# A change to a kernel

A Trainium2 kernel in raw Bass. Each change is traced through the code before it is run; then its result is given, and at the end why.

## The inputs

From the reference program:

~~~python
kernel_name = 'mk_gnn_preln_d4_gnn_r32_8cfa77'
~~~

The reference program's inputs, by name, type and shape:

~~~text
x: float32 [3125, 48]
src: int32 [103125]
dst: int32 [103125]
edge_attr_40: float32 [103125, 40]
edge_type_8: int32 [103125]
edge_weight: float32 [103125]
edge_weight1: float32 [103125, 1]
node_type_119: int32 [3125]
node_vec: float32 [3125]
L0_gnn_W_self1: float32 [48, 48]
L0_gnn_W_neigh1: float32 [48, 48]
L0_gnn_b1: float32 [48]
L0_gnn_W_self2: float32 [48, 48]
L0_gnn_W_neigh2: float32 [48, 48]
L0_gnn_b2: float32 [48]
L1_gnn_weight1: float32 [8, 48, 48]
L1_gnn_weight2: float32 [8, 48, 48]
L1_gnn_bias1: float32 [48]
L1_gnn_bias2: float32 [48]
L2_gnn_W1: float32 [48, 40]
L2_gnn_b1: float32 [48]
L2_gnn_W2: float32 [48, 48]
L2_gnn_b2: float32 [48]
L2_gnn_emb: float32 [119, 32]
L2_gnn_adaptW: float32 [32, 32]
L2_gnn_gamma: float32 [48]
L2_gnn_beta: float32 [48]
~~~

## The kernel

This version passes the check below. Parts that the changes do not touch are left out, as marked.

~~~python
from contextlib import ExitStack
import concourse.bass as bass
from concourse import mybir
P = 128
ALU = mybir.AluOpType
ACT = mybir.ActivationFunctionType
AX_X = mybir.AxisListType.X
F32 = mybir.dt.float32
BF16 = mybir.dt.bfloat16
I32 = mybir.dt.int32
N = 3125
E = 103125
F = 48
ATTR = 40
RELS = 8
GDIM = 32
KINDS = 119
TILES = -(-N // P)
LAST = N - (TILES - 1) * P
NODES = TILES * P
U = 8
GROUP = P * U
PAIRS = -(-E // (2 * GROUP))
GROUPS = 2 * PAIRS
CHUNKS = GROUPS * U
FULL = E // GROUP
TAIL = E - FULL * GROUP
TAIL_P, TAIL_U = divmod(TAIL, U)
BUCKETS = TILES + 1
TURNS = -(-(-(-E // P) + TILES) // 16)
SLOTS = TURNS * 16
PAD_CHUNKS = -(-(CHUNKS * P - E) // P)
ROW1 = SLOTS + PAD_CHUNKS
ROW2 = SLOTS + -(-(SLOTS * P - E) // P)
SLOT_COLS = -(-SLOTS // P)
SRC, REL, LANE_D, WEIGHT, CUT, TILE_S, LANE_S = range(7)
META = 8
EDGE = F + META
MSG = 52
W0 = 96
H = 4
G = 4
BUCKET_COLS = 64
CUTOFF = 6.0
EPS = 1e-5
BIG = 1e38
# ... lines 47 to 53 stand in the diff
    def done(self, ins):
        self.n += 1
        ins.then_inc(self.sem, 1)
        self.eng.wait_ge(self.sem, self.start + self.n)
class Phase(ExitStack):
    def __init__(self, nc):
        super().__init__()
        self.nc, self.sems = nc, []
    def semaphore(self, name):
        self.sems.append(self.nc.alloc_semaphore(name))
        return self.sems[-1]
    def __exit__(self, *error):
        self.nc.clear_and_free_semaphores(self.sems)
        self.nc.all_engine_barrier()
        return super().__exit__(*error)
def bc(ap, n):
    return ap.unsqueeze(len(ap.shape)).broadcast_to(list(ap.shape) + [n])
# ... lines 71 to 74 left out
def row_of(vector):
    return vector.rearrange("(a f) -> a f", a=1)
# ... lines 77 to 80 left out
def layernorm_relu(dve, act, s, x, h, tmp, stat, steps, ln_var, ln_std, turn, relu=True):
    if act is not None:
        act.wait_ge(ln_var, turn)
# ... lines 84 to 89 left out
    dve.tensor_reduce(stat[:, 1, :], tmp, AX_X, ALU.add).then_inc(ln_var, 1)
    dve.wait_ge(ln_std, turn)
# ... lines 92 to 97 left out
def setup_phase(nc, s, d):
    with Phase(nc) as ctx:
# ... lines 100 to 116 left out
        adapt = sb("adapt", [GDIM, GDIM])
# ... lines 118 to 121 left out
        q_ps = ctx.enter_context(nc.psum_tensor("q_ps", [P, 512], F32))
# ... lines 123 to 138 left out
        s_q = sem("s_q")
        s_qc = sem("s_qc")
        s_pq = sem("s_pq")
        s_h = sem("s_h")
        s_out = sem("s_out")
        flat = lambda t: t[:, :, :].rearrange("p g u -> p (g u)")
        with nc.Block() as block:
            @block.sync
            def _(sp):
                sp.wait_ge(s_blank, 1)
                sp.dma_start(s.x[:, 0:TILES - 1, :], node_rows(d.x, 0, P, 0, TILES - 1)).then_inc(s_x, 16)
                sp.dma_start(s.x[0:LAST, TILES - 1, :], d.x[(TILES - 1) * P:N, :]).then_inc(s_x, 16)
                for dram, tile in ((d.dst, dst_i), (d.src, src_i), (d.edge_type_8, typ_i), (d.edge_weight, dist), (d.edge_weight1, w1)):
                    v = dram if len(dram.shape) == 1 else dram.rearrange("e a -> (e a)")
                    cut = FULL * GROUP + TAIL_P * U
                    sp.dma_start(tile[:, 0:FULL, :], v[0:FULL * GROUP].rearrange("(g p u) -> p g u", p=P, u=U)).then_inc(s_edges, 16)
# ... lines 155 to 257 left out
class Ranks:
# ... lines 259 to 266 left out
        self.rows = sb("rank_rows", [P, width], I32)
# ... lines 268 to 282 left out
    def count_bucket(self, dve, s, key, t, steps):
        steps.done(dve.tensor_scalar(self.match[:, :], key, s.iota[:, bass.ds(t, 1)], None, ALU.is_equal))
        steps.done(dve.tensor_reduce(self.count[:, bass.ds(t, 1)], self.match[:, :], AX_X, ALU.add))
# ... lines 286 to 304 left out
    def place_bucket(self, dve, s, key, t, steps):
        match, cum, term, pos = self.match, self.cum, self.term, self.pos
        steps.done(dve.tensor_scalar(match[:, :], key, s.iota[:, bass.ds(t, 1)], None, ALU.is_equal))
        steps.done(dve.tensor_tensor_scan(cum[:, :], match[:, :], self.none[:, :], 0.0, ALU.add, ALU.add))
        steps.done(dve.scalar_tensor_tensor(term[:, :], cum[:, :], self.base[:, bass.ds(t, 1)], match[:, :], ALU.add, ALU.mult))
        steps.done(dve.tensor_tensor(pos[:, :], pos[:, :], term[:, :], ALU.add))
    def finish(self, dve, steps):
        cell, rows = self.cell, self.rows
# ... lines 313 to 319 left out
def rank_phase(nc, s, d, ranks):
    with Phase(nc) as ctx:
        s_step = ctx.semaphore("rank1_step")
# ... lines 323 to 325 left out
        s_out = ctx.semaphore("rank1_out")
# ... lines 327 to 330 left out
        with nc.Block() as block:
            @block.vector
            def _(dve):
                steps = Steps(dve, s_step)
                ranks.clear(dve, steps)
                at = steps.n
# ... lines 337 to 342 left out
                at = steps.n
# ... lines 344 to 368 left out
def sort_phase(nc, s, d, rows):
    with Phase(nc) as ctx:
# ... lines 371 to 381 left out
        edge = [sb(f"edge_{h}", [P, U, EDGE]) for h in range(2)]
        at = [sb(f"at_{h}", [P, U], I32) for h in range(2)]
# ... lines 384 to 392 left out
        s_turned = sem("sort_turned")
# ... lines 394 to 396 left out
        s_gate = sem("sort_gate")
        s_gated = sem("sort_gated")
        s_staged = [sem(f"sort_staged{h}") for h in range(2)]
        s_go = sem("sort_go")
        s_pe_go = sem("sort_pe_go")
        s_sent = [sem(f"sort_sent{h}") for h in range(2)]
        with nc.Block() as block:
            @block.sync
            def _(sp):
# ... lines 406 to 408 left out
                sp.dma_start(b2[:, :], row_of(d.L2_gnn_b2).broadcast_to([P, F])).then_inc(s_w, 16)
                sp.sem_inc(s_turned, 1)
                sp.sem_inc(s_turned, 1)
                with sp.Fori(0, PAIRS - 1) as i:
                    for h in range(2):
                        sp.wait_ge(s_turned, i * 2 + (h + 1))
                        sp.dma_start(attr[h][:, :, :], d.edge_attr_40[bass.ds(i * (2 * GROUP) + h * GROUP, GROUP), :].rearrange(
                            "(p u) f -> p u f", u=U)).then_inc(s_attr[h], 16)
                cut = FULL * GROUP + TAIL_P * U
                for h in range(2):
                    sp.wait_ge(s_turned, 2 * (PAIRS - 1) + h + 1)
                    ins = sp.dma_start(attr[h][:, :, :].rearrange("p u f -> p (u f)"), d.zeros.rearrange("(p a) -> p a", p=P))
                    if h == 0:
                        ins.then_inc(s_zero, 16)
                        sp.wait_ge(s_zero, 16)
                        sp.dma_start(attr[0][0:TAIL_P, :, :], d.edge_attr_40[FULL * GROUP:cut, :].rearrange("(p u) f -> p u f", u=U)).then_inc(s_tail, 16)
# ... lines 425 to 428 left out
            def _(pe):
                pe.wait_ge(s_w, 64)
                pe.transpose(tr_ps[0:ATTR, 0:F], w1_raw[:, :], s.ident[0:F, 0:F])
                pe.transpose(tr_ps[0:F, F:2 * F], w2_raw[:, :], s.ident[0:F, 0:F]).then_inc(s_wt, 1)
                pe.wait_ge(s_wc, 2)
                with pe.Fori(0, PAIRS) as i:
                    for h in range(2):
# ... lines 436 to 438 left out
                        pe.sem_inc(s_pe_go, 1)
                        for u in range(U):
                            last = pe.transpose(tr_ps[0:ATTR, u * P:(u + 1) * P], attr[h][:, u, :], s.ident[:, :])
                        last.then_inc(s_turned, 1)
                        pe.wait_ge(s_attr_t, g + 2)
                        pe.wait_ge(s_act, g + 1)
                        pe.sem_inc(s_pe_go, 1)
                        for c in range(0, U * P, 512):
                            last = pe.matmul(z_ps[0:F, c:c + 512], w1_t[:, :], attr_t[:, c:c + 512], start=True, stop=True)
                        last.then_inc(s_z, 1)
                        pe.wait_ge(s_act, g + 2)
                        pe.wait_ge(s_gated, g + 1)
                        pe.sem_inc(s_pe_go, 1)
                        for u in range(U):
                            last = pe.matmul(g_ps[:, u, 0:F], act_t[:, u * P:(u + 1) * P], w2_t[:, :], start=True, stop=True)
                        last.then_inc(s_gate, 1)
            @block.scalar
            def _(act):
                act.sem_inc(s_attr_t, 1)
                act.sem_inc(s_act, 1)
                act.sem_inc(s_gate, 1)
                act.wait_ge(s_wt, 1)
                act.copy(w1_t[:, :], tr_ps[0:ATTR, 0:F]).then_inc(s_wc, 1)
                act.copy(w2_t[:, :], tr_ps[0:F, F:2 * F]).then_inc(s_wc, 1)
                act.sem_inc(s_z, 1)
# ... lines 464 to 478 stand in the diff
                dve.wait_ge(s_w, 64)
                with dve.Fori(0, PAIRS) as i:
                    for h in range(2):
                        g = i * 2 + h
                        dve.wait_ge(s_sent[h], i * (16 * U) + 16)
                        dve.wait_ge(s_gate, g + 2)
                        dve.tensor_tensor(edge[h][:, :, 0:F], g_ps[:, :, 0:F], mid(b2[:, :], U), ALU.add).then_inc(s_gated, 1)
            @block.gpsimd
            def _(pool):
                for h in range(2):
                    pool.dma_start(edge[h][:, 0, :], d.zeros.rearrange("(p a) -> p a", p=P)[:, 0:EDGE]).then_inc(s_sent[h], 16)
                with pool.Fori(0, PAIRS) as i:
                    for h in range(2):
                        pool.wait_ge(s_staged[h], i * 2 + 2)
                        pool.sem_inc(s_go, 1)
                        pool.wait_ge(s_gated, i * 2 + (h + 2))
                        pool.sem_inc(s_go, 1)
                        for u in range(U):
                            pool.indirect_dma_start(d.sorted1, bass.IndirectOffsetOnAxis(ap=at[h][:, u:u + 1], axis=0),
                                                    edge[h][:, u, :], None).then_inc(s_sent[h], 16)
                for h in range(2):
                    pool.wait_ge(s_sent[h], PAIRS * 16 * U + 16)
def reload_phase(nc, s, d, ranks2):
    with Phase(nc) as ctx:
        s_in = ctx.semaphore("reload_in")
        s_step = ctx.semaphore("reload_step")
        with nc.Block() as block:
            @block.sync
            def _(sp):
                sp.dma_start(s.edge[:, :, :], d.sorted1.rearrange("(p k) w -> p k w", p=P)[:, 0:SLOTS, F:EDGE]).then_inc(s_in, 16)
            @block.vector
            def _(dve):
                ranks2.clear(dve, Steps(dve, s_step))
                dve.memset(s.edge_top[:, :], 0.0)
                dve.tensor_copy(s.chunk_tile[:, :], s.chunk_tile_i[:, :])
                dve.wait_ge(s_in, 16)
                dve.tensor_copy(s.lane_d[:, :], s.edge[:, :, LANE_D])
                dve.tensor_copy(s.weight[:, :], s.edge[:, :, WEIGHT])
                dve.tensor_copy(s.tile_s[:, :], s.edge[:, :, TILE_S])
def open_sums(pe, s, acc):
    for b in range(0, 32, 8):
        pe.matmul(acc[:, b:b + 8, :], s.zeros_b[:, 0:P], s.zeros_b[:, :], start=True, stop=False, skip_group_check=True)
def close_sums(dve, s, acc, used):
    for b in range(0, TILES, 8):
# ... lines 523 to 529 stand in the diff
    with Phase(nc) as ctx:
        sb = lambda n, shape, dt=F32: ctx.enter_context(nc.sbuf_tensor(f"{name}_{n}", shape, dt))
        ring = lambda n, shape, dt=F32: [sb(f"{n}{h}", shape, dt) for h in range(H)]
        sems = lambda n: [ctx.semaphore(f"{name}_{n}{h}") for h in range(H)]
        stage = ring("stage", [P, G], I32)
        rows = ring("rows", [P, G, width])
        scaled = ring("scaled", [P, G, width]) if weight is not None else rows
        onehot = ring("onehot", [P, G, P])
        masked = ring("masked", [P, G, P]) if find_max or edge_max else None
        line = sb("line", [P, SLOTS]) if join_max else None
        acc = ctx.enter_context(nc.psum_tensor(f"{name}_acc", [P, 32, 64], F32))
        if find_max or edge_max:
            side = [ctx.enter_context(nc.psum_tensor(f"{name}_side{h}", [P, G, P], F32)) for h in range(H)]
        if adapt:
            onehot_b = ring("onehot_b", [P, G, P], BF16)
# ... lines 545 to 551 stand in the diff
        s_go = ctx.semaphore(f"{name}_go")
        s_step = ctx.semaphore(f"{name}_step")
# ... lines 554 to 560 stand in the diff
                def _(sp):
# ... lines 562 to 576 stand in the diff
                    for h in range(H):
                        pool.wait_ge(s_staged[h], i + 1)
                        pool.sem_inc(s_go, 1)
                        for u in range(G):
                            pool.indirect_dma_start(rows[h][:, u, :], None, table,
# ... lines 582 to 671 stand in the diff
        sb = lambda n, shape, dt=F32: ctx.enter_context(nc.sbuf_tensor(f"send_{n}", shape, dt))
        ring = lambda n, shape, dt=F32: [sb(f"{n}{h}", shape, dt) for h in range(H)]
        sems = lambda n: [ctx.semaphore(f"send_{n}{h}") for h in range(H)]
        stage = ring("stage", [P, G], I32)
        gate = ring("gate", [P, G, F])
        msg = ring("msg", [P, G, MSG])
        onehot_b = ring("onehot_b", [P, G, P], BF16)
        turned = ring("turned", [P, G, P])
        coef = sb("coef", [P, SLOTS])
        turn_ps = [ctx.enter_context(nc.psum_tensor(f"send_turn{h}", [P, G, P], BF16)) for h in range(H)]
        h_ps = [ctx.enter_context(nc.psum_tensor(f"send_h{h}", [P, G, 64], F32)) for h in range(H)]
        s_gate, s_staged, s_narrow, s_turned, s_copied, s_h, s_mixed, s_msg, s_sent = (
# ... lines 684 to 690 stand in the diff
            def _(sp):
                for h in range(H):
                    sp.sem_inc(s_msg[h], 1)
# ... lines 694 to 710 stand in the diff
                    pool.dma_start(msg[h][:, :, :].rearrange("p g w -> p (g w)"),
                                   d.zeros.rearrange("(p a) -> p a", p=P)[:, 0:G * MSG]).then_inc(s_sent[h], 16)
                with pool.Fori(0, TURNS) as i:
                    for h in range(H):
                        pool.wait_ge(s_staged[h], i * 3 + 3)
                        pool.sem_inc(s_go, 1)
                        pool.wait_ge(s_msg[h], i + 2)
                        pool.sem_inc(s_go, 1)
                        for u in range(G):
                            pool.indirect_dma_start(d.sorted2, bass.IndirectOffsetOnAxis(ap=stage[h][:, u:u + 1], axis=0),
                                                    msg[h][:, u, :], None).then_inc(s_sent[h], 16)
                for h in range(H):
                    pool.wait_ge(s_sent[h], TURNS * 16 * G + 16)
            @block.vector
# ... lines 725 to 801 stand in the diff
        sb = lambda n, shape, dt=F32: ctx.enter_context(nc.sbuf_tensor(f"{layer}_{n}", shape, dt))
        sem = lambda n: ctx.semaphore(f"{layer}_{n}")
        both = sb("both", [P, TILES, 2 * F])
        w = sb("w", [2 * F, F])
        b = sb("b", [P, F])
        deg = sb("deg", [P, TILES])
        res = sb("res", [P, TILES, F])
        tmp = sb("tmp", [P, TILES, F])
        part = sb("part", [P, NG, 2 * F])
        part_t = sb("part_t", [2 * F, NG, P])
        t_ps = ctx.enter_context(nc.psum_tensor(f"{layer}_t", [P, 8, P], F32))
        o_ps = ctx.enter_context(nc.psum_tensor(f"{layer}_o", [P, NG, 64], F32))
        s_w = sem("s_w")
        s_step = sem("s_step")
        s_both = sem("s_both")
        s_part = sem("s_part")
# ... lines 818 to 823 left out
        s_h = sem("s_h")
# ... lines 825 to 829 left out
        with nc.Block() as block:
            @block.sync
            def _(sp):
                sp.dma_start(w[0:F, :], w_self).then_inc(s_w, 16)
                sp.dma_start(w[F:2 * F, :], w_neigh).then_inc(s_w, 16)
                sp.dma_start(b[:, :], row_of(bias).broadcast_to([P, F])).then_inc(s_w, 16)
                if first:
                    sp.wait_ge(s_h, 1)
                    put_table(sp, d.table, s.tab[:, :, 0:W0], W0, s_out)
                    sp.wait_ge(s_out, 16)
                else:
                    sp.dma_start(d.seg_max.rearrange("(t p) -> p t", p=P), s.seg_max[:, 0:TILES]).then_inc(s_out, 16)
                    sp.wait_ge(s_out, 16)
                    sp.dma_start(s.max_rows[:, :], row_of(d.seg_max).broadcast_to([P, NODES])).then_inc(s_back, 16)
                    sp.wait_ge(s_tile, 1)
                    sp.dma_start(d.chunk_tile2.rearrange("(j p) -> p j", p=P), ranks.tile_i[:, :]).then_inc(s_out, 16)
# ... lines 846 to 848 left out
            def _(act):
                act.wait_ge(s_both, 1)
                with act.Fori(0, NTURNS) as i:
                    act.copy(part[:, :, :], both[:, bass.ds(i * NG, NG), :]).then_inc(s_part, 1)
                    act.wait_ge(s_t, i + 1)
                    act.copy(part_t[:, :, :], t_ps[0:2 * F, 0:NG, :]).then_inc(s_tc, 1)
                    act.wait_ge(s_o, i + 1)
                    act.sem_inc(s_part, 1)
# ... lines 857 to 874 left out
            def _(dve):
                steps = Steps(dve, s_step)
                dve.sem_inc(s_res, 1)
# ... lines 878 to 880 left out
                dve.tensor_tensor(both[:, :, F:], s.agg[:, :, 0:F], bc(deg[:, :], F), ALU.mult).then_inc(s_both, 1)
# ... lines 882 to 885 left out
                with dve.Fori(0, NTURNS) as i:
                    dve.wait_ge(s_o, i + 1)
                    dve.tensor_tensor(res[:, bass.ds(i * NG, NG), :], o_ps[:, :, 0:F], mid(b[:, :], NG), ALU.add).then_inc(s_res, 1)
                dve.wait_ge(s_res, NTURNS + 1)
                if first:
                    dve.tensor_scalar(s.h[:, :, :], res[:, :, :], 0.0, None, ALU.max)
                    dve.tensor_scalar(s.tab[:, :, 0:F], res[:, :, :], 0.0, None, ALU.max).then_inc(s_h, 1)
# ... lines 893 to 981 left out
def join_phase(nc, s, d, name, stage, ranks=None):
    with Phase(nc) as ctx:
        sb = lambda n, shape, dt=F32: ctx.enter_context(nc.sbuf_tensor(f"{name}_{n}", shape, dt))
        sem = lambda n: ctx.semaphore(f"{name}_{n}")
        rows = sb("rows", [P, 2, F])
# ... lines 987 to 990 left out
        s_w, s_step, s_var, s_std, s_h, s_out, s_arg, s_exp = (
            sem(n) for n in ("s_w", "s_step", "s_var", "s_std", "s_h", "s_out", "s_arg", "s_exp"))
        vectors = {"relation": [d.L1_gnn_bias2], "gated": [d.L2_gnn_gamma, d.L2_gnn_beta], "softmax": []}[stage]
        with nc.Block() as block:
# ... lines 995 to 1020 left out
            def _(dve):
# ... lines 1022 to 1032 left out
                elif stage == "gated":
# ... lines 1034 to 1043 left out
                    dve.tensor_copy(s.tab[:, :, 0:F], s.h[:, :, :]).then_inc(s_h, 1)
                else:
# ... lines 1046 to 1053 left out
                    dve.tensor_tensor(y[:, :, :], s.x[:, :, :], tmp[:, :, :], ALU.add).then_inc(s_h, 1)
def build(nc, x, src, dst, edge_attr_40, edge_type_8, edge_weight, edge_weight1, node_type_119, node_vec, out,
# ... lines 1056 to 1087 left out
    with ExitStack() as ctx:
        ctx.enter_context(nc.allow_non_contiguous_dma(reason="one word per node or chunk"))
# ... lines 1090 to 1095 left out
        d.chunk_tile1 = dram("chunk_tile1", (SLOT_COLS * P,), I32)
        d.chunk_tile2 = dram("chunk_tile2", (SLOT_COLS * P,), I32)
        d.seg_max = dram("seg_max_rows", (NODES,))
        d.zeros = dram("zeros_rows", (P * U * ATTR,))
        s.x = sb("x", [P, TILES, F])
        s.h = sb("h", [P, TILES, F])
        s.agg = sb("agg", [P, TILES, F + 1])
        s.tab = sb("tab", [P, TILES, W0])
        s.stat = sb("stat", [P, 4, TILES])
        s.nvec = sb("nvec", [P, TILES])
        s.qnode = sb("qnode", [P, TILES, GDIM + 1])
        s.iota = sb("iota", [P, P])
        s.iota_b = sb("iota_b", [P, P], BF16)
        s.ident = sb("ident", [P, P])
        s.ident_b = sb("ident_b", [P, P], BF16)
        s.ones = sb("ones", [P, P])
        s.lower = sb("lower", [P, P])
        s.zeros = sb("zeros", [P, 512])
        s.zeros_b = sb("zeros_b", [P, 512], BF16)
        s.lane = sb("lane", [P, 1])
        s.eps = sb("eps", [P, 1])
        s.half_pi = sb("half_pi", [P, 1])
# ... lines 1118 to 1124 stand in the diff
            s.meta = ss("meta", [P, CHUNKS, META])
            s.tile_d = ss("tile_d", [P, CHUNKS])
            setup_phase(nc, s, d)
            with ExitStack() as ranking:
                rb = lambda n, shape, dt=F32: ranking.enter_context(nc.sbuf_tensor("d_" + n, shape, dt))
                ranks = Ranks(rb, ranking.enter_context(nc.psum_tensor("d_rank_ps", [P, 2, BUCKET_COLS], F32)), CHUNKS, ROW1)
                rank_phase(nc, s, d, ranks)
                sort_phase(nc, s, d, ranks.rows)
        s.edge = sb("edge", [P, SLOTS, META])
        s.lane_d = sb("lane_d", [P, SLOTS])
        s.tile_s = sb("tile_s", [P, SLOTS])
        s.weight = sb("weight", [P, SLOTS])
        s.chunk_tile = sb("chunk_tile", [P, SLOTS])
        s.top = sb("top", [P, SLOTS])
        s.edge_top = sb("edge_top", [P, SLOTS])
        s.adapt = sb("edge_adapt", [P, SLOTS])
        s.mult = sb("mult", [P, SLOTS])
        s.ex = sb("ex", [P, SLOTS])
        s.seg_max = sb("seg_max", [P, TURNS])
        s.max_rows = sb("max_rows", [P, NODES])
        ranks = Ranks(sb, None, SLOTS, ROW2)
        reload_phase(nc, s, d, ranks)
# ... lines 1147 to 1150 left out
        with nc.psum_tensor("s_rank_ps", [P, 2, BUCKET_COLS], F32) as ranks.ps:
# ... lines 1152 to 1179 left out
~~~

## The check

Each version is built for the chip and then run in the instruction-level simulator with its race detector on. The run must end, and the outputs must be finite and agree with the reference within bounds. A version can fail by a data race, a semaphore race, a deadlock, NaN or inf, wrong values, a read of memory that it has not written, or a refusal by the build. The simulator fills memory that was never written with NaN and refuses most reads of bytes that still belong to an earlier tile.

## Change 1, to the kernel above

~~~diff
--- before.py
+++ after.py
@@ -47,7 +47,7 @@
 NG = 5
 NTURNS = TILES // NG
 HALF_PI = 1.5707963267948966
-assert FULL == GROUPS - 2 and N % P and TILES % NG == 0 and E // P + TILES <= SLOTS and H * G == 16 and BUCKETS <= TURNS
+assert FULL == GROUPS - 2 and N % P and TILES % NG == 0 and E // P + TILES <= SLOTS and H * G == 16 and BUCKETS <= TURNS and TURNS % H == 0
 class Steps:
     def __init__(self, eng, sem, start=0):
         self.eng, self.sem, self.start, self.n = eng, sem, start, 0
@@ -464,15 +464,15 @@
                 with act.Fori(0, PAIRS) as i:
                     for h in range(2):
                         g = i * 2 + h
-                        act.wait_ge(s_sent[h], i * (16 * U) + 16)
-                        act.copy(edge[h][:, :, F:EDGE], s.meta[:, bass.ds(i * (2 * U) + h * U, U), :]).then_inc(s_staged[h], 1)
-                        act.copy(at[h][:, :], rows[:, bass.ds(i * (2 * U) + h * U, U)]).then_inc(s_staged[h], 1)
                         act.wait_ge(s_turned, g + 3)
                         act.wait_ge(s_z, g + 1)
                         act.copy(attr_t[:, :], tr_ps[0:ATTR, :]).then_inc(s_attr_t, 1)
                         act.wait_ge(s_z, g + 2)
                         act.wait_ge(s_gate, g + 1)
                         act.activation(act_t[:, :], z_ps[0:F, :], ACT.Silu, bias=b1[:, 0:1]).then_inc(s_act, 1)
+                        act.wait_ge(s_sent[h], i * (16 * U) + 16)
+                        act.copy(edge[h][:, :, F:EDGE], s.meta[:, bass.ds(i * (2 * U) + h * U, U), :]).then_inc(s_staged[h], 1)
+                        act.copy(at[h][:, :], rows[:, bass.ds(i * (2 * U) + h * U, U)]).then_inc(s_staged[h], 1)
             @block.vector
             def _(dve):
                 dve.sem_inc(s_gated, 1)
@@ -523,7 +523,7 @@
         n = min(8, TILES - b)
         dve.tensor_copy(s.agg[:, b:b + n, 0:used], acc[:, b:b + n, 0:used])
 def load_tiles(s, pe, chunk_tile, i):
-    pe.reg_load(s.tile_regs, row_of(chunk_tile[bass.ds(i * (H * G), H * G)]))
+    pe.reg_load(s.tile_regs, row_of(chunk_tile[bass.ds(i * (H * G), (H + 1) * G)]))
     return [pe.snap(r, min_val=0, max_val=TILES - 1) for r in s.tile_regs]
 def edge_pass(nc, s, d, name, table, width, used, index, weight=None, ranks=None,
               find_max=False, join_max=False, adapt=False, edge_max=False):
@@ -545,7 +545,7 @@
             turned = ring("turned", [P, G, P])
             prod = ring("prod", [P, G, GDIM])
             turn_ps = ctx.enter_context(nc.psum_tensor(f"{name}_turn", [P, H, G, P], BF16))
-            q_ps = ctx.enter_context(nc.psum_tensor(f"{name}_q", [P, H, G, 64], F32))
+            q_ps = ctx.enter_context(nc.psum_tensor(f"{name}_q", [P, 2, 8, 64], F32))
         s_staged, s_rows, s_scaled, s_onehot, s_added = sems("staged"), sems("rows"), sems("scaled"), sems("onehot"), sems("added")
         s_masked, s_side, s_side_read = sems("masked"), sems("side"), sems("side_read")
         s_narrow, s_turned, s_copied, s_q, s_q_read = sems("narrow"), sems("turned"), sems("copied"), sems("q"), sems("q_read")
@@ -554,7 +554,7 @@
         s_sum = ctx.semaphore(f"{name}_sum")
         s_fill = ctx.semaphore(f"{name}_fill")
         ready, per = (s_scaled, 1) if weight is not None else (s_rows, 16 * G)
-        at = lambda i, h: i * (H * G) + h * G
+        at = lambda i, ahead, h: i * (H * G) + (ahead * H + h) * G
         with nc.Block() as block:
             if find_max:
                 @block.sync
@@ -562,15 +562,29 @@
                     sp.wait_ge(s_fill, fill(sp, d.sorted2, s.sentinel2, s_fill))
             @block.scalar
             def _(act):
+                def stage_indices(i, ahead, h):
+                    act.copy(stage[h][:, :], index[:, bass.ds(at(i, ahead, h), G)]).then_inc(s_staged[h], 1)
+                def copy_turned(i, ahead, h):
+                    if adapt:
+                        act.wait_ge(s_turned[h], i + (ahead + 1))
+                        act.wait_ge(s_q[h], i + (ahead + 1))
+                        act.copy(turned[h][:, :, :], turn_ps[:, h, :, :]).then_inc(s_copied[h], 1)
+                def turn(i, last):
+                    for h in range(H):
+                        if not last or h < H - 1:
+                            copy_turned(i, (h + 1) // H, (h + 1) % H)
+                        if not last:
+                            act.wait_ge(s_added[h], i + 2)
+                            if adapt:
+                                act.wait_ge(s_q_read[h], i + 2)
+                            stage_indices(i, 1, h)
                 for h in range(H):
                     act.sem_inc(s_added[h], 1)
-                with act.Fori(0, TURNS) as i:
-                    for h in range(H):
-                        act.wait_ge(s_added[h], i + 1)
-                        act.copy(stage[h][:, :], index[:, bass.ds(at(i, h), G)]).then_inc(s_staged[h], 1)
-                        if adapt:
-                            act.wait_ge(s_turned[h], i + 1)
-                            act.copy(turned[h][:, :, :], turn_ps[:, h, :, :]).then_inc(s_copied[h], 1)
+                    stage_indices(0, 0, h)
+                copy_turned(0, 0, 0)
+                with act.Fori(0, TURNS - 1) as i:
+                    turn(i, False)
+                turn(TURNS - 1, True)
             @block.gpsimd
             def _(pool):
                 with pool.Fori(0, TURNS) as i:
@@ -582,90 +596,115 @@
                                                     bass.IndirectOffsetOnAxis(ap=stage[h][:, u:u + 1], axis=0)).then_inc(s_rows[h], 16)
             @block.vector
             def _(dve):
-                steps_per = (H if find_max or edge_max else 0) + (H if adapt else 0) + (5 if join_max else 0) + (4 if edge_max else 0)
-                with dve.Fori(0, TURNS) as i:
-                    turn = Steps(dve, s_step, i * steps_per)
+                steps_ahead = 1 if find_max or edge_max else 0
+                steps_turn = (steps_ahead + (1 if adapt else 0)) * H + (5 if join_max else 0) + (4 if edge_max else 0)
+                def before_rows(i, ahead, h, steps):
+                    k = at(i, ahead, h)
+                    dve.wait_ge(s_added[h], i + (ahead + 1))
+                    for u in range(G):
+                        last = dve.tensor_scalar(onehot[h][:, u, :], s.iota[:, :], s.lane_d[:, bass.ds(k + u, 1)], None, ALU.is_equal)
+                    last.then_inc(s_onehot[h], 1)
+                    if adapt:
+                        for u in range(G):
+                            last = dve.tensor_scalar(onehot_b[h][:, u, :], s.iota_b[:, :], s.lane_d[:, bass.ds(k + u, 1)], None, ALU.is_equal)
+                        last.then_inc(s_narrow[h], 1)
+                    if find_max:
+                        dve.wait_ge(s_onehot[h], i + (ahead + 1))
+                        steps.done(dve.tensor_scalar(masked[h][:, :, :], onehot[h][:, :, :], BIG, -BIG, ALU.mult, ALU.add))
+                        dve.tensor_tensor(masked[h][:, :, :], masked[h][:, :, :], bc(s.weight[:, bass.ds(k, G)], P),
+                                          ALU.add).then_inc(s_masked[h], 1)
+                        dve.wait_ge(s_side[h], i + (ahead + 1))
+                        dve.tensor_reduce(s.top[:, bass.ds(k, G)], side[h][:, :, :], AX_X, ALU.max).then_inc(s_side_read[h], 1)
+                    if edge_max:
+                        dve.wait_ge(s_side[h], i + (ahead + 1))
+                        dve.wait_ge(s_onehot[h], i + (ahead + 1))
+                        dve.tensor_tensor(masked[h][:, :, :], onehot[h][:, :, :], side[h][:, :, :], ALU.mult).then_inc(s_side_read[h], 1)
+                        dve.wait_ge(s_side_read[h], i + (ahead + 2))
+                        steps.done(dve.tensor_reduce(s.edge_top[:, bass.ds(k, G)], masked[h][:, :, :], AX_X, ALU.add))
+                def after_rows(i, h, steps):
+                    k = at(i, 0, h)
+                    if weight is not None:
+                        dve.wait_ge(s_rows[h], i * (16 * G) + 16 * G)
+                        dve.tensor_tensor(scaled[h][:, :, 0:used], rows[h][:, :, 0:used], bc(weight[:, bass.ds(k, G)], used),
+                                          ALU.mult).then_inc(s_scaled[h], 1)
+                    if adapt:
+                        dve.wait_ge(s_q[h], i + 2)
+                        dve.wait_ge(s_rows[h], i * (16 * G) + 16 * G)
+                        dve.tensor_copy(s.mult[:, bass.ds(k, G)], q_ps[:, h % 2, 0:G, GDIM])
+                        dve.tensor_tensor(prod[h][:, :, :], q_ps[:, h % 2, 0:G, 0:GDIM], rows[h][:, :, F + 1:F + 1 + GDIM], ALU.mult).then_inc(s_q_read[h], 1)
+                        dve.wait_ge(s_q_read[h], i + 2)
+                        steps.done(dve.tensor_reduce(s.adapt[:, bass.ds(k, G)], prod[h][:, :, :], AX_X, ALU.add))
+                def turn(i, last):
+                    steps = Steps(dve, s_step, i * steps_turn + steps_ahead)
                     for h in range(H):
-                        k = at(i, h)
-                        dve.wait_ge(s_added[h], i + 1)
-                        for u in range(G):
-                            last = dve.tensor_scalar(onehot[h][:, u, :], s.iota[:, :], s.lane_d[:, bass.ds(k + u, 1)], None, ALU.is_equal)
-                        last.then_inc(s_onehot[h], 1)
-                        if adapt:
-                            for u in range(G):
-                                last = dve.tensor_scalar(onehot_b[h][:, u, :], s.iota_b[:, :], s.lane_d[:, bass.ds(k + u, 1)], None, ALU.is_equal)
-                            last.then_inc(s_narrow[h], 1)
-                        if find_max:
-                            dve.wait_ge(s_onehot[h], i + 1)
-                            turn.done(dve.tensor_scalar(masked[h][:, :, :], onehot[h][:, :, :], BIG, -BIG, ALU.mult, ALU.add))
-                            dve.tensor_tensor(masked[h][:, :, :], masked[h][:, :, :], bc(s.weight[:, bass.ds(k, G)], P),
-                                              ALU.add).then_inc(s_masked[h], 1)
-                            dve.wait_ge(s_side[h], i + 1)
-                            dve.tensor_reduce(s.top[:, bass.ds(k, G)], side[h][:, :, :], AX_X, ALU.max).then_inc(s_side_read[h], 1)
-                        if edge_max:
-                            dve.wait_ge(s_side[h], i + 1)
-                            dve.wait_ge(s_onehot[h], i + 1)
-                            dve.tensor_tensor(masked[h][:, :, :], onehot[h][:, :, :], side[h][:, :, :], ALU.mult).then_inc(s_side_read[h], 1)
-                            dve.wait_ge(s_side_read[h], i + 2)
-                            turn.done(dve.tensor_reduce(s.edge_top[:, bass.ds(k, G)], masked[h][:, :, :], AX_X, ALU.add))
-                        if weight is not None:
-                            dve.wait_ge(s_rows[h], i * (16 * G) + 16 * G)
-                            dve.tensor_tensor(scaled[h][:, :, 0:used], rows[h][:, :, 0:used], bc(weight[:, bass.ds(k, G)], used),
-                                              ALU.mult).then_inc(s_scaled[h], 1)
-                        if adapt:
-                            dve.wait_ge(s_q[h], i + 1)
-                            dve.wait_ge(s_rows[h], i * (16 * G) + 16 * G)
-                            dve.tensor_copy(s.mult[:, bass.ds(k, G)], q_ps[:, h, :, GDIM])
-                            dve.tensor_tensor(prod[h][:, :, :], q_ps[:, h, :, 0:GDIM], rows[h][:, :, F + 1:F + 1 + GDIM], ALU.mult).then_inc(s_q_read[h], 1)
-                            dve.wait_ge(s_q_read[h], i + 1)
-                            turn.done(dve.tensor_reduce(s.adapt[:, bass.ds(k, G)], prod[h][:, :, :], AX_X, ALU.add))
+                        if not last or h < H - 1:
+                            before_rows(i, (h + 1) // H, (h + 1) % H, steps)
+                        after_rows(i, h, steps)
                     if join_max:
-                        turn.done(dve.tensor_scalar(line[:, :], s.chunk_tile[:, :], s.iota[:, bass.ds(i, 1)], -BIG, ALU.not_equal, ALU.mult))
-                        turn.done(dve.tensor_tensor(line[:, :], line[:, :], s.top[:, :], ALU.add))
-                        turn.done(dve.tensor_reduce(s.seg_max[:, bass.ds(i, 1)], line[:, :], AX_X, ALU.max))
-                        ranks.count_bucket(dve, s, s.tile_s[:, :], i, turn)
+                        steps.done(dve.tensor_scalar(line[:, :], s.chunk_tile[:, :], s.iota[:, bass.ds(i, 1)], -BIG, ALU.not_equal, ALU.mult))
+                        steps.done(dve.tensor_tensor(line[:, :], line[:, :], s.top[:, :], ALU.add))
+                        steps.done(dve.tensor_reduce(s.seg_max[:, bass.ds(i, 1)], line[:, :], AX_X, ALU.max))
+                        ranks.count_bucket(dve, s, s.tile_s[:, :], i, steps)
                     if edge_max:
-                        ranks.place_bucket(dve, s, s.tile_s[:, :], i, turn)
+                        ranks.place_bucket(dve, s, s.tile_s[:, :], i, steps)
+                if adapt:
+                    for h in range(H):
+                        dve.sem_inc(s_q_read[h], 1)
+                before_rows(0, 0, 0, Steps(dve, s_step))
+                with dve.Fori(0, TURNS - 1) as i:
+                    turn(i, False)
+                turn(TURNS - 1, True)
                 dve.wait_ge(s_sum, 1)
                 close_sums(dve, s, acc, used)
             @block.tensor
             def _(pe):
-                if find_max or edge_max:
-                    for h in range(H):
-                        pe.sem_inc(s_side_read[h], 1)
-                open_sums(pe, s, acc)
-                with pe.Fori(0, TURNS) as i:
+                def before_rows(i, ahead, h, tiles):
+                    if find_max:
+                        pe.wait_ge(s_masked[h], i + (ahead + 1))
+                        pe.wait_ge(s_side_read[h], i + (ahead + 1))
+                        for u in range(G):
+                            last = pe.transpose(side[h][:, u, :], masked[h][:, u, :], s.ident[:, :])
+                        last.then_inc(s_side[h], 1)
+                    if edge_max:
+                        pe.wait_ge(s_side_read[h], i + (ahead + 1))
+                        for u in range(G):
+                            last = pe.matmul(side[h][:, u, :], s.ident[:, :], s.max_rows[:, bass.ds(tiles[u] * P, P)],
+                                             start=True, stop=True)
+                        last.then_inc(s_side[h], 1)
+                    if adapt:
+                        pe.wait_ge(s_narrow[h], i + (ahead + 1))
+                        pe.wait_ge(s_copied[h], i + (ahead + 1))
+                        for u in range(G):
+                            last = pe.transpose(turn_ps[:, h, u, :], onehot_b[h][:, u, :], s.ident_b[:, :])
+                        last.then_inc(s_turned[h], 1)
+                        pe.wait_ge(s_copied[h], i + (ahead + 2))
+                        pe.wait_ge(s_q_read[(h + 2) % H], i + (ahead + h // 2 + 1))
+                        for u in range(G):
+                            last = pe.matmul(q_ps[:, h % 2, u, 0:GDIM + 1], turned[h][:, u, :], s.qnode[:, bass.ds(tiles[u], 1), :],
+                                             start=True, stop=True)
+                        last.then_inc(s_q[h], 1)
+                def turn(i, last_turn):
                     tiles = load_tiles(s, pe, d.chunk_tile1, i)
                     for h in range(H):
-                        if find_max:
-                            pe.wait_ge(s_masked[h], i + 1)
-                            pe.wait_ge(s_side_read[h], i + 1)
-                            for u in range(G):
-                                last = pe.transpose(side[h][:, u, :], masked[h][:, u, :], s.ident[:, :])
-                            last.then_inc(s_side[h], 1)
-                        if edge_max:
-                            pe.wait_ge(s_side_read[h], i + 1)
-                            for u in range(G):
-                                last = pe.matmul(side[h][:, u, :], s.ident[:, :], s.max_rows[:, bass.ds(tiles[h * G + u] * P, P)],
-                                                 start=True, stop=True)
-                            last.then_inc(s_side[h], 1)
-                        if adapt:
-                            pe.wait_ge(s_narrow[h], i + 1)
-                            for u in range(G):
-                                last = pe.transpose(turn_ps[:, h, u, :], onehot_b[h][:, u, :], s.ident_b[:, :])
-                            last.then_inc(s_turned[h], 1)
-                            pe.wait_ge(s_copied[h], i + 1)
-                            for u in range(G):
-                                last = pe.matmul(q_ps[:, h, u, 0:GDIM + 1], turned[h][:, u, :], s.qnode[:, bass.ds(tiles[h * G + u], 1), :],
-                                                 start=True, stop=True)
-                            last.then_inc(s_q[h], 1)
-                            pe.wait_ge(s_q_read[h], i + 1)
+                        if not last_turn or h < H - 1:
+                            before_rows(i, (h + 1) // H, (h + 1) % H, tiles[(h + 1) * G:(h + 2) * G])
                         pe.wait_ge(ready[h], i * per + per)
                         pe.wait_ge(s_onehot[h], i + 1)
                         for u in range(G):
                             last = pe.matmul(acc[:, bass.ds(tiles[h * G + u], 1), 0:used], onehot[h][:, u, :],
                                              scaled[h][:, u, 0:used], start=False, stop=False, skip_group_check=True)
                         last.then_inc(s_added[h], 1)
+                for h in range(H):
+                    if find_max or edge_max:
+                        pe.sem_inc(s_side_read[h], 1)
+                    if adapt:
+                        pe.sem_inc(s_q[h], 1)
+                        pe.sem_inc(s_copied[h], 1)
+                open_sums(pe, s, acc)
+                before_rows(0, 0, 0, load_tiles(s, pe, d.chunk_tile1, 0)[0:G])
+                with pe.Fori(0, TURNS - 1) as i:
+                    turn(i, False)
+                turn(TURNS - 1, True)
                 pe.drain().then_inc(s_sum, 1)
 def send_pass(nc, s, d, rows2):
     with Phase(nc) as ctx:
@@ -684,7 +723,7 @@
             sems(n) for n in ("gate", "staged", "narrow", "turned", "copied", "h", "mixed", "msg", "sent"))
         s_step = ctx.semaphore("send_step")
         s_go = ctx.semaphore("send_go")
-        at = lambda i, h: i * (H * G) + h * G
+        at = lambda i, ahead, h: i * (H * G) + (ahead * H + h) * G
         v = d.sorted1.rearrange("(p k) w -> p k w", p=P)
         with nc.Block() as block:
             @block.sync
@@ -694,17 +733,25 @@
                 with sp.Fori(0, TURNS) as i:
                     for h in range(H):
                         sp.wait_ge(s_msg[h], i + 1)
-                        sp.dma_start(gate[h][:, :, :], v[:, bass.ds(at(i, h), G), 0:F]).then_inc(s_gate[h], 16)
+                        sp.dma_start(gate[h][:, :, :], v[:, bass.ds(at(i, 0, h), G), 0:F]).then_inc(s_gate[h], 16)
             @block.scalar
             def _(act):
-                with act.Fori(0, TURNS) as i:
+                def copy_turned(i, ahead, h):
+                    act.wait_ge(s_turned[h], i + (ahead + 2))
+                    act.wait_ge(s_h[h], i + (ahead + 1))
+                    act.copy(turned[h][:, :, :], turn_ps[h][:, :, :]).then_inc(s_copied[h], 1)
+                def turn(i, last):
                     for h in range(H):
+                        if not last or h < H - 1:
+                            copy_turned(i, (h + 1) // H, (h + 1) % H)
                         act.wait_ge(s_sent[h], i * (16 * G) + 16)
-                        act.copy(stage[h][:, :], rows2[:, bass.ds(at(i, h), G)]).then_inc(s_staged[h], 1)
-                        act.copy(msg[h][:, :, F], s.mult[:, bass.ds(at(i, h), G)]).then_inc(s_staged[h], 1)
-                        act.copy(msg[h][:, :, F + 1], s.edge[:, bass.ds(at(i, h), G), LANE_S]).then_inc(s_staged[h], 1)
-                        act.wait_ge(s_turned[h], i + 1)
-                        act.copy(turned[h][:, :, :], turn_ps[h][:, :, :]).then_inc(s_copied[h], 1)
+                        act.copy(stage[h][:, :], rows2[:, bass.ds(at(i, 0, h), G)]).then_inc(s_staged[h], 1)
+                        act.copy(msg[h][:, :, F], s.mult[:, bass.ds(at(i, 0, h), G)]).then_inc(s_staged[h], 1)
+                        act.copy(msg[h][:, :, F + 1], s.edge[:, bass.ds(at(i, 0, h), G), LANE_S]).then_inc(s_staged[h], 1)
+                copy_turned(0, 0, 0)
+                with act.Fori(0, TURNS - 1) as i:
+                    turn(i, False)
+                turn(TURNS - 1, True)
             @block.gpsimd
             def _(pool):
                 for h in range(H):
@@ -725,77 +772,100 @@
             def _(dve):
                 steps = Steps(dve, s_step)
                 steps.done(dve.tensor_tensor(coef[:, :], s.mult[:, :], s.edge[:, :, CUT], ALU.mult))
-                with dve.Fori(0, TURNS) as i:
-                    turn = Steps(dve, s_step, i * H + 1)
+                def write_onehots(i, ahead, h):
+                    dve.wait_ge(s_turned[h], i + (ahead + 1))
+                    for u in range(G):
+                        last = dve.tensor_scalar(onehot_b[h][:, u, :], s.iota_b[:, :], s.lane_d[:, bass.ds(at(i, ahead, h) + u, 1)], None, ALU.is_equal)
+                    last.then_inc(s_narrow[h], 1)
+                def turn(i, last):
+                    ordered = Steps(dve, s_step, i * H + 1)
                     for h in range(H):
-                        k = at(i, h)
-                        for u in range(G):
-                            last = dve.tensor_scalar(onehot_b[h][:, u, :], s.iota_b[:, :], s.lane_d[:, bass.ds(k + u, 1)], None, ALU.is_equal)
-                        last.then_inc(s_narrow[h], 1)
+                        k = at(i, 0, h)
+                        if not last or h < H - 1:
+                            write_onehots(i, (h + 1) // H, (h + 1) % H)
                         dve.wait_ge(s_gate[h], i * 16 + 16)
-                        turn.done(dve.tensor_tensor(gate[h][:, :, :], gate[h][:, :, :], bc(s.adapt[:, bass.ds(k, G)], F), ALU.add))
-                        dve.wait_ge(s_h[h], i + 1)
+                        ordered.done(dve.tensor_tensor(gate[h][:, :, :], gate[h][:, :, :], bc(s.adapt[:, bass.ds(k, G)], F), ALU.add))
+                        dve.wait_ge(s_h[h], i + 2)
                         dve.tensor_tensor(gate[h][:, :, :], gate[h][:, :, :], h_ps[h][:, :, 0:F], ALU.mult).then_inc(s_mixed[h], 1)
                         dve.wait_ge(s_mixed[h], i + 1)
                         dve.wait_ge(s_sent[h], i * (16 * G) + 16)
                         dve.tensor_tensor(msg[h][:, :, 0:F], gate[h][:, :, :], bc(coef[:, bass.ds(k, G)], F), ALU.mult).then_inc(s_msg[h], 1)
+                for h in range(H):
+                    dve.sem_inc(s_turned[h], 1)
+                write_onehots(0, 0, 0)
+                with dve.Fori(0, TURNS - 1) as i:
+                    turn(i, False)
+                turn(TURNS - 1, True)
             @block.tensor
             def _(pe):
+                def features(i, ahead, h, tiles):
+                    pe.wait_ge(s_narrow[h], i + (ahead + 1))
+                    for u in range(G):
+                        last = pe.transpose(turn_ps[h][:, u, :], onehot_b[h][:, u, :], s.ident_b[:, :])
+                    last.then_inc(s_turned[h], 1)
+                    pe.wait_ge(s_copied[h], i + (ahead + 1))
+                    pe.wait_ge(s_msg[h], i + (ahead + 1))
+                    for u in range(G):
+                        last = pe.matmul(h_ps[h][:, u, 0:F], turned[h][:, u, :], s.h[:, bass.ds(tiles[u], 1), :],
+                                         start=True, stop=True)
+                    last.then_inc(s_h[h], 1)
+                for h in range(H):
+                    pe.sem_inc(s_h[h], 1)
                 with pe.Fori(0, TURNS) as i:
                     tiles = load_tiles(s, pe, d.chunk_tile1, i)
                     for h in range(H):
-                        pe.wait_ge(s_narrow[h], i + 1)
-                        for u in range(G):
-                            last = pe.transpose(turn_ps[h][:, u, :], onehot_b[h][:, u, :], s.ident_b[:, :])
-                        last.then_inc(s_turned[h], 1)
-                        pe.wait_ge(s_copied[h], i + 1)
-                        pe.wait_ge(s_msg[h], i + 1)
-                        for u in range(G):
-                            last = pe.matmul(h_ps[h][:, u, 0:F], turned[h][:, u, :], s.h[:, bass.ds(tiles[h * G + u], 1), :],
-                                             start=True, stop=True)
-                        last.then_inc(s_h[h], 1)
+                        features(i, 0, h, tiles[h * G:(h + 1) * G])
 def source_pass(nc, s, d):
     with Phase(nc) as ctx:
         sb = lambda n, shape, dt=F32: ctx.enter_context(nc.sbuf_tensor(f"source_{n}", shape, dt))
         ring = lambda n, shape, dt=F32: [sb(f"{n}{h}", shape, dt) for h in range(H)]
         sems = lambda n: [ctx.semaphore(f"source_{n}{h}") for h in range(H)]
-        msg = ring("msg", [P, G, MSG])
+        msg = ring("msg", [P, H * G, MSG])
         onehot = ring("onehot", [P, G, P])
         acc = ctx.enter_context(nc.psum_tensor("source_acc", [P, 32, 64], F32))
         s_msg, s_onehot, s_added = sems("msg"), sems("onehot"), sems("added")
+        s_used = sems("used")
         s_sum = ctx.semaphore("source_sum")
         v = d.sorted2.rearrange("(p k) w -> p k w", p=P)
         with nc.Block() as block:
             @block.sync
             def _(sp):
-                for h in range(H):
-                    sp.sem_inc(s_added[h], 1)
-                with sp.Fori(0, TURNS) as i:
-                    for h in range(H):
-                        sp.wait_ge(s_added[h], i + 1)
-                        sp.dma_start(msg[h][:, :, :], v[:, bass.ds(i * (H * G) + h * G, G), :]).then_inc(s_msg[h], 16)
+                for b in range(H):
+                    sp.sem_inc(s_used[b], 1)
+                with sp.Fori(0, TURNS // H) as i:
+                    for b in range(H):
+                        sp.wait_ge(s_used[b], i + 1)
+                        sp.dma_start(msg[b][:, :, :], v[:, bass.ds(i * (H * H * G) + b * H * G, H * G), :]).then_inc(s_msg[b], 16)
             @block.vector
             def _(dve):
-                with dve.Fori(0, TURNS) as i:
-                    for h in range(H):
-                        dve.wait_ge(s_msg[h], i * 16 + 16)
-                        for u in range(G):
-                            last = dve.tensor_scalar(onehot[h][:, u, :], s.iota[:, :], msg[h][:, u, F + 1:F + 2], None, ALU.is_equal)
-                        last.then_inc(s_onehot[h], 1)
+                with dve.Fori(0, TURNS // H) as i:
+                    for b in range(H):
+                        dve.wait_ge(s_msg[b], i * 16 + 16)
+                        for h in range(H):
+                            dve.wait_ge(s_added[h], i * H + (b + 1))
+                            for u in range(G):
+                                k = h * G + u
+                                last = dve.tensor_scalar(onehot[h][:, u, :], s.iota[:, :], msg[b][:, k, F + 1:F + 2], None, ALU.is_equal)
+                            last.then_inc(s_onehot[h], 1)
                 dve.wait_ge(s_sum, 1)
                 close_sums(dve, s, acc, F + 1)
             @block.tensor
             def _(pe):
+                for h in range(H):
+                    pe.sem_inc(s_added[h], 1)
                 open_sums(pe, s, acc)
-                with pe.Fori(0, TURNS) as i:
-                    tiles = load_tiles(s, pe, d.chunk_tile2, i)
-                    for h in range(H):
-                        pe.wait_ge(s_msg[h], i * 16 + 16)
-                        pe.wait_ge(s_onehot[h], i + 1)
-                        for u in range(G):
-                            last = pe.matmul(acc[:, bass.ds(tiles[h * G + u], 1), 0:F + 1], onehot[h][:, u, :],
-                                             msg[h][:, u, 0:F + 1], start=False, stop=False, skip_group_check=True)
-                        last.then_inc(s_added[h], 1)
+                with pe.Fori(0, TURNS // H) as i:
+                    for b in range(H):
+                        tiles = load_tiles(s, pe, d.chunk_tile2, i * H + b)
+                        pe.wait_ge(s_msg[b], i * 16 + 16)
+                        for h in range(H):
+                            pe.wait_ge(s_onehot[h], i * H + (b + 1))
+                            for u in range(G):
+                                k = h * G + u
+                                last = pe.matmul(acc[:, bass.ds(tiles[k], 1), 0:F + 1], onehot[h][:, u, :],
+                                                 msg[b][:, k, 0:F + 1], start=False, stop=False, skip_group_check=True)
+                            last.then_inc(s_added[h], 1)
+                        pe.sem_inc(s_used[b], 1)
                 pe.drain().then_inc(s_sum, 1)
 def sage_phase(nc, s, d, layer, w_self, w_neigh, bias, ranks=None):
     with Phase(nc) as ctx:
@@ -1118,7 +1188,7 @@
         s.iota_slot = sb("iota_slot", [P, SLOT_COLS])
         s.chunk_tile_i = sb("chunk_tile_i", [P, SLOTS], I32)
         s.sentinel2 = sb("sentinel2", [P, 16, MSG])
-        s.tile_regs = [nc.tensor.alloc_register(f"tile{n}") for n in range(H * G)]
+        s.tile_regs = [nc.tensor.alloc_register(f"tile{n}") for n in range((H + 1) * G)]
         with ExitStack() as sorting:
             ss = lambda n, shape, dt=F32: sorting.enter_context(nc.sbuf_tensor(n, shape, dt))
             s.sentinel1 = ss("sentinel1", [P, 16, EDGE])
~~~

### Trace

1. Hunks in order. Constants: TILES 25, TURNS 52, SLOTS 832, SLOT_COLS 7, H = G = 4.
- Assert adds `TURNS % H == 0`.
- sort_phase ACT: the `s_sent[h]` wait and the copies into `edge[h]` and `at[h]` move behind the Silu.
- `load_tiles` loads 20 entries instead of 16.
- `q_ps` becomes [P, 2, 8, 64]; `at` gains `ahead`.
- edge_pass ACT, DVE and PE are pipelined one slot ahead, with new seeds on `s_q`, `s_copied`, `s_q_read`.
- send_pass: `at` again; ACT and DVE run ahead; seeds on `s_turned`, `s_h`.
- source_pass: `msg` becomes [P, 16, 52], `s_used` is new, loops run 13 trips of 4.
- `tile_regs` grows to 20.

2. 52 % 4 = 0, so the assert holds. `load_tiles` at i = 51 reads entries 816..835 of a tensor of 896, in bounds. Entries 832..835 lie past SLOTS. `chunk_tile2` is stored whole from `ranks.tile_i[:, :]` through "(j p) -> p j". The writer of `chunk_tile1` is left out. The last turn uses only `tiles[0:16]`.

3. sort_phase: does the move close a cycle? ACT's staging of group g now follows the Silu and waits for the scatter of g−2. Pool waits `s_staged[h] >= i*2+2` and `s_gated`. DVE waits `s_sent[h]` and `s_gate`. PE needs `s_act >= g+2`, given before the staging. No party that feeds `s_sent` for g−2 needs staging of g. The writes to `edge[h]` and `at[h]` keep their `s_sent` wait directly in front.

4. edge_pass ACT, overwriting `stage[h]`. Trip i+1 is staged after `s_added[h] >= i+2`, meaning the seed plus the acc matmuls of trip i. Those waited on `ready[h]`, which implies the gather of trip i completed. With adapt it also waits `s_q_read[h] >= i+2` (seed plus trip i), which covers DVE's read of `rows[h]` before Pool's next gather. Counts: prologue gives `s_staged` 1, trip i gives i+2, and Pool waits i+1. Trip 50 stages at(50,1,3) = 828..831, in range.

5. Progress with adapt. Number slots n = 4i+h. PE order: before_rows(n+1), then acc(n). ACT order: copy_turned(n+1), wait added(n), wait q_read(n), stage. DVE order: before_rows(n+1), after_rows(n). Start: DVE slot 0 waits `s_added[0] >= 1` (seed) and writes the onehots; PE transposes; ACT copies (`s_turned[0] >= 1`, `s_q[0] >= 1` by seed). PE waits `s_copied[0] >= 2`, then `s_q_read[2] >= 1` (seed), and runs the q matmul. For slot (0, h=2) PE waits `s_q_read[0] >= 2`, DVE's read of slot 0, the previous user of bank h % 2. For (ahead 1, h=0) it waits `s_q_read[2] >= i+2`, slot n−2 again. DVE's after_rows(n−2) comes after its before_rows(n−1), which needs only added(n−5). The chain advances.

6. `q_ps` banks: [2, 8, 64] fp32 is 2 KiB per half, one bank each. PE writes bank (n+1) % 2 while DVE reads bank n % 2. The `tensor_copy` into `s.mult` carries no increment; the following `tensor_tensor` on the same queue carries `s_q_read`, as before the change. PSUM total: acc 4 banks, turn_ps 2, q_ps 2, which is 8.

7. `turn_ps` [P, 4, 4, 128] bf16 is 1 KiB per h, so h = 0,1 share a bank and h = 2,3 share one. The Trainium skill's page "PSUM — Partial Sum Buffer" states that two engines on one bank and quadrant collide even at different addresses. Can PE's transpose of slot n+1 overlap ACT's copy of slot n? PE passes `s_copied[h] >= i+ahead+2`, ACT's completed copy of n, before issuing anything of n+1. ACT copies n+1 only after `s_turned`, attached to the last transpose. The two alternate strictly, so the suspicion closes.

8. find_max and edge_max. `steps_ahead` is 1 for the prologue. Each trip makes 4 before_rows steps plus the tail, matching `steps_turn`; the last trip makes 3, and its waits use its own running n. join_max reads `s.top` whole; the call arguments are left out. `side[h]` is one bank each, guarded by `s_side_read[h] >= i+ahead+1` with a seed. `masked[h]` is rewritten after `s_added[h]` of the previous trip, which follows the PE transposes in order. With weight, `scaled[h]` is written in after_rows(n), behind the `s_added` wait made in before_rows(n).

9. send_pass. `s_turned[h]` seed 1, trip j gives j+2. DVE rewrites `onehot_b[h]` for trip j after j+1, the transpose of j−1. ACT waits j+2 for the data and `s_h[h] >= j+1` before overwriting `turned[h]`. PE overwrites `turn_ps[h]` after having waited on `s_copied[h]` for trip j−1 itself. `h_ps[h]` is guarded by `s_msg[h] >= i+1`. DVE waits `s_h >= i+2`. Cycle test: ACT's copy(n+1) needs transpose(n+1), which needs matmul(n), which needs copy(n) and msg(n−4); all lie earlier. No fault here.

10. source_pass, `onehot[h]`. Seed 1 on `s_added[h]`; use number m = 4i+b waits m+1, the matmuls of use m−1. PE waits `s_onehot[h] >= m+1`. The last load covers 12·64+48 = 816..831. SBUF grows by about 10 KiB per partition; the total cannot be formed.

11. source_pass, refill of `msg[b]`. The old code let the DMA wait on `s_added[h]`, attached by `last.then_inc` to the reading matmul. The new DMA waits `sp.wait_ge(s_used[b], i + 1)`, and the increment is `pe.sem_inc(s_used[b], 1)`, a standalone instruction after the matmuls. The same PSUM page warns that a sequencer instruction waits only for earlier instructions to be dispatched, not completed, so an increment attached to the engine instruction or a drain signals completion, and a standalone one does not by itself. Trip 0, b = 0: PE waits `s_onehot[3] >= 1`, issues four matmuls reading `msg[0][:, 12:16, 0:49]`, then raises `s_used[0]` to 2. No PE wait on `s_added` stands between. SP at i = 1 has already issued b = 0..3 of trip 0 on the seeds, passes `s_used[0] >= 2`, and overwrites all of `msg[0]`. DVE's reads are covered through the `s_onehot` waits. The matmuls for h = 0..2 are not covered either: PE never waited on their completion, and DVE's `s_added` waits before onehot[3] concern the earlier use. DMA write and matmul read of `msg[0]` are unordered.

12. Semaphore races: every seed is made by one engine before any wait can need a larger value. `s_added`'s seed is ACT's in edge_pass, and PE's increment follows DVE's wait on that seed. `s_q_read` and `s_turned` seeds precede dependent increments. `s_copied` is seeded by PE before the transpose that ACT's increment depends on. None is ambiguous.

13. Weighing. Step 11 is a missing order on every schedule, a write after read on `msg[b]` from trip 1 onward. The unseen tail of `chunk_tile1` and the 20 registers are open points that the printed lines do not decide. The forecast is a data race in source_pass.

Verdict before the run: it fails with a data race (chance of passing: 14 in 100).

### Result

The version failed with a data race.

~~~text
RaceCondition: Single-core race (core 0)
WRITE(source_msg0) without proper synchronization with prior op READ(source_msg0) which is PE instruction #9648, but this WRITE is only synchronized with PE instructions through #9635. The current op is SDMA packets on HWDGE queue of SP (qSPDynamicHW) engines 0,1,2,3,4,5,6,7,8,9,10,11,12,13,14,15 (#488 on engine 0).
Prior Instruction I-5681 :  PE Matmult out=[dt.float32@source_acc_set:R[PE_tmp_5679][[2048, 128], [1, 49]]] in=[dt.float32@source_msg0_set+416:[[832, 128], [1, 49]], dt.float32@source_onehot2_set:[[512, 128], [1, 128]]] start_tensor_calc=False stop_tensor_calc=False tile_size=(128, 128) tile_position=(0, 0) 
Current Instruction I-5404 :  SP DMACopy out=[dt.float32@source_msg0_set:[[832, 128], [1, 832]], R64[SP_bcreg0_lo:SP_bcreg0_hi]] in=[dt.float32@sorted2_set:R[SP_tmp_5402][[44668, 128], [1, 832]], R64[SP_bcreg0_lo:SP_bcreg0_hi]] queue=qSPDynamicHW mode=Copy oob_is_err=True cce_op=AluOpType.bypass single_packet=False ant_dge_precooked=True  update:S[source_msg0]+=16
~~~

## Trying a fix

Step 11 found this: the WRITE is SP's refill of `source_msg0`, and the READ, at element 416 = 8 * 52 beside `source_onehot2`, is the matmul for h = 2, u = 0. `s_used[b]` must count completed matmuls; a drain does, and `s_added[h]` keeps its increments. Other printed `sem_inc` lines need no change.

~~~diff
--- before.py
+++ after.py
@@ -866,5 +866,5 @@
                                                  msg[b][:, k, 0:F + 1], start=False, stop=False, skip_group_check=True)
                             last.then_inc(s_added[h], 1)
-                        pe.sem_inc(s_used[b], 1)
+                        pe.drain().then_inc(s_used[b], 1)
                 pe.drain().then_inc(s_sum, 1)
 def sage_phase(nc, s, d, layer, w_self, w_neigh, bias, ranks=None):
~~~

The drain finishes every matmul that reads `msg[b]` before `s_used[b]` rises, and DVE's reads come earlier through `s_onehot`. Counts stay: seed 1, one increment per trip, and SP waits i + 1. The next increment still follows the refill through `s_msg[b]`, so no semaphore race or cycle arises. `pe.drain().then_inc` already closes the pass, though outside a loop. The remaining risk is a fault hidden in later phases or in the values. Chance of passing: 88 in 100.

The patched version passed the check.

The pass bears out the forecast: the drain orders the matmuls' reads of `msg[b]` before the refill, and the hidden fault that it feared did not show (the patched version was not run on a chip). It cures the fault and keeps the larger loads and `s_used`. It gives up PE's overlap across batches: each batch's matmuls finish before the next batch's begin. No other printed place needs mending.

## Why change 1 failed

The Trainium skill's page "PSUM — Partial Sum Buffer" decides the case: an increment signals completion when it is attached to the engine instruction or to a drain, not when it stands alone behind it. Before the change, `last.then_inc(s_added[h], 1)` on the reading matmuls protected each refill.

By the same rule a chip is exposed too: a matmul can read the messages of the batch four later, which refills the same buffer (not run).

The trace in hindsight. The forecast was right, and step 11 decided it by the real cause. One clause there may look too wide but is true: "The matmuls for h = 0..2 are not covered either". From batch 1 on, PE's wait on `s_onehot[3]` follows DVE's wait on `s_added[3]`; that orders the previous batch only, so the clause holds for the batch at hand. Steps 2 and 8 rested on left-out lines (the writer of `chunk_tile1`, the call arguments). The patched version keeps the 20-entry load and the 20 registers, which settles both doubts of step 13 for the check. The trace named no second fault, and the run showed none.

To carry over. When a change lets a DMA refill a buffer that matmuls read, check that the count it waits for implies that those matmuls have completed. An increment attached with `then_inc` to the last reading matmul or to a drain does. A standalone `sem_inc` behind the matmuls does so only if its engine has first waited for their completion or drained.
